# Windowed attention block with MLP, followed by a block-diagonal spectral filter block

A Trainium2 kernel in raw Bass, and a series of changes to it. Each change is traced through the code, then its result is given.

The kernel keeps each engine on its own instruction queue and orders the queues with explicit semaphores. Tensor-engine results go through eight PSUM banks: `bank_order` gives every product a bank and a turn, and each bank has a `bank_full` and a `bank_free` counter that the producer and the readers raise. The attention loop runs `NH + 3` trips, with a first score product for head `n` that finds row maxima and a second one for head `n - 2` whose exponentials the Scalar engine takes. The Sync and Pool queues copy per-head operands into the rotating slots of `qop` and `kop` while later weights are loaded into space that is no longer used. The MLP and the spectral stages follow, with reads of the banks divided between the Scalar and Vector engines, and the result is stored through `out_stored`.

## The inputs

The reference program's inputs, by name, type and shape:

~~~text
x: float32 [4, 16, 16, 192]
L0_conv_ln1_g: float32 [192]
L0_conv_ln1_b: float32 [192]
L0_conv_qkv_w: float32 [192, 576]
L0_conv_qkv_b: float32 [576]
L0_conv_proj_w: float32 [192, 192]
L0_conv_proj_b: float32 [192]
L0_conv_rel_pos_h: float32 [27, 16]
L0_conv_rel_pos_w: float32 [27, 16]
L0_conv_ln2_g: float32 [192]
L0_conv_ln2_b: float32 [192]
L0_conv_fc1_w: float32 [192, 768]
L0_conv_fc1_b: float32 [768]
L0_conv_fc2_w: float32 [768, 192]
L0_conv_fc2_b: float32 [192]
L1_conv_w1: float32 [2, 8, 24, 24]
L1_conv_b1: float32 [2, 8, 24]
L1_conv_w2: float32 [2, 8, 24, 24]
L1_conv_b2: float32 [2, 8, 24]
~~~

## The kernel

This version passes the check below. Parts that the changes do not touch are left out, as marked.

~~~python
from contextlib import ExitStack
import concourse.bass as bass
from concourse import mybir
import numpy as np
F32 = mybir.dt.float32
F32R = mybir.dt.float32r
ALU = mybir.AluOpType
ACT = mybir.ActivationFunctionType
AX = mybir.AxisListType
B, H, W, C = 4, 16, 16, 192
NH, HD, WS = 12, 16, 14
MLP = 768
EPS = 1e-6
CF = C // 2
NT = B * H * W // 128
HH = NH // 2
WIN = WS * WS
HWIN = WIN // 2
GC = B * WIN
QB, QR, QN = GC, GC + 128, GC + 256
PADB = (WS - 2) * WS
PADR = WS * (WS - 2) + (WS - 2) * 2
KB, KPB = GC, GC + 112
KR = KPB + PADB
KPR = KR + 128
KN = KPR + PADR
BIG = 1e30
NB = 8
BS = C // NB
SHRINK = 0.01
NW = 9
CAS = C + 2
def tables():
    t = {}
    t["ident"] = np.eye(128)
    t["mask6"] = np.repeat(np.eye(HH), HD, axis=0)
    t["half4"] = 0.5 * np.repeat(np.eye(NB // 2), BS, axis=0)
    q = np.zeros((128, QN))
    k = np.zeros((128, KN))
    def key(col, kh, kw):
        for part in range(2):
            k[64 + 2 * kh + part, col] = 1
            k[96 + 2 * kw + part, col] = 1
# ... lines 44 to 116 left out
def bank_order():
    count, place = [0] * 8, {}
    def add(key, bank):
        place[key] = (bank, count[bank])
        count[bank] += 1
    turn = [0]
    def rotate(keys):
        for key in keys:
            add(key, turn[0] % 8)
            turn[0] += 1
# ... lines 127 to 163 left out
    rotate([("fb", n) for n in range(4)])
    rotate([("fc", f, p) for f in range(2) for p in range(2)])
    rotate([("m1", f, x, p) for p in range(2) for f in range(2) for x in range(2)])
    rotate([("m2", n) for n in range(3)])
    rotate([("ia", f, n) for n in range(3) for f in range(2)])
# ... lines 169 to 171 left out
def build(nc, a):
    place = bank_order()
    ctx = ExitStack()
    with ctx:
        def sb(name, shape, dt=F32):
            return ctx.enter_context(nc.sbuf_tensor(name, shape, dt))
        def sem(name):
            return ctx.enter_context(nc.semaphore(name))
        bank = [ctx.enter_context(nc.psum_tensor(f"bank{i}", [128, 512], F32)) for i in range(8)]
        bank_full = [sem(f"bank_full{i}") for i in range(8)]
        bank_free = [sem(f"bank_free{i}") for i in range(8)]
        def ps(key):
            return bank[place[key][0]]
        def filled(key):
            return bank_full[place[key][0]]
        def emptied(key):
            return bank_free[place[key][0]]
        def is_full(key):
            return bank_full[place[key][0]], place[key][1] + 1
        def is_read(key):
            return bank_free[place[key][0]], place[key][1] + 1
        def is_free(key):
            return bank_free[place[key][0]], place[key][1]
        ident = sb("ident", [128, 128])
        mask6 = sb("mask6", [CF, HH])
        xt = sb("xt", [128, NT, C])
        ln1 = sb("ln1", [CF, 2, 2])
# ... lines 199 to 204 left out
        f1b = sb("f1b", [128, 6])
        gelu_warm = sb("gelu_warm", [128, 1])
        f1s = sb("f1s", [128, 6])
        stats = sb("stats", [128, 2, NT, 6])
# ... lines 209 to 213 left out
        with ExitStack() as early:
            wqkv = early.enter_context(nc.sbuf_tensor("wqkv", [CF, 2, 3 * C], F32))
            relpos = early.enter_context(nc.sbuf_tensor("relpos", [2 * WS - 1, 2, HH, HD], F32))
        wf1 = sb("wf1", [CF, 2, 2, MLP], F32R)
        wf2 = sb("wf2", [128, 6, C])
        half4 = sb("half4", [CF, NB // 2])
        w12 = sb("w12", [CF, 2, 2, 2, BS])
        b1c = sb("b1c", [CF, 2, 2])
        b20c = sb("b20c", [CF, 2])
        b2r = sb("b2r", [128, 2, C])
        NOP, NOK = 4, 5
        Q_STEPS = [(0, 0), (0, 1), (0, 2)]
        K_STEPS = [(0, 3), (0, 4), (0, 5)]
        R_STEPS = [(1, 0), (1, 1), (1, 2), (1, 3)]
        W_STEPS = [(8, 3), (9, 3), (10, 3), (11, 3)]
        B_STEPS = [(10, 3), (10, 5), (11, 1), (11, 3), (11, 4), (11, 5)]
        AHEAD = 2
        negmax = sb("negmax", [128, 2, 10])
        negmax2 = sb("negmax2", [128, 2, 20])
        maxg = sb("maxg", [16, 2, HWIN], F32R)
        maxw = sb("maxw", [4, 2, 128], F32R)
        def raw(t):
            return t.bitcast(F32)
        ARENA = 33440
        arena = sb("arena", [128, ARENA])
        with ExitStack() as scores:
            qop = scores.enter_context(nc.sbuf_tensor("qop", [128, NOP, QN], F32R))
            kop = scores.enter_context(nc.sbuf_tensor("kop", [128, NOK, KN], F32R))
        with ExitStack() as mlp:
            h2t = mlp.enter_context(nc.sbuf_tensor("h2t", [CF, 2, 2, 1024], F32R))
        later = sb("later", [128, NOP * QN + NOK * KN])
        def layout(*items, at=0):
            views = []
# ... lines 247 to 276 left out
        xn_at = vaug_at + 11 * NH * 32
        wf1_raw, = layout((CF, (2, MLP), F32))
        xn = arena[:, xn_at:xn_at + NT * C].rearrange("p (t c) -> p t c", t=NT)
        rows_at = xn_at + NT * C
# ... lines 281 to 305 left out
        def over(at, rows, a, b):
            return later[0:rows, at:at + a * b].rearrange("p (a b) -> p a b", a=a)
# ... lines 308 to 317 left out
        ibq = arena[:, x1_at:x1_at + 8 * CAS].rearrange("p (j c) -> p j c", j=8)
        y2 = xt
        res = x1n
        x_in = [sem(f"x_in{i}") for i in range(2)]
        small_in = sem("small_in")
# ... lines 323 to 328 left out
        late_in = sem("late_in")
        wf1_in = sem("wf1_in")
        wf1_high = sem("wf1_high")
        wf1_split = sem("wf1_split")
# ... lines 333 to 348 left out
        v_padded = sem("v_padded")
        q_loaded = [sem(f"q_loaded{i}") for i in range(NOP)]
        k_loaded = [sem(f"k_loaded{i}") for i in range(NOK)]
        r_loaded = [sem(f"r_loaded{i}") for i in range(NOP)]
        max_found = sem("max_found")
        max_high = sem("max_high")
# ... lines 355 to 360 left out
        y_stored = sem("y_stored")
        y2_in = sem("y2_in")
        wsum_done = sem("wsum_done")
        wbd_done = sem("wbd_done")
        wps_done = sem("wps_done")
        bsum_done = sem("bsum_done")
        wab_half = sem("wab_half")
        fb_kept = sem("fb_kept")
        ib_kept = sem("ib_kept")
        clipped = sem("clipped")
        shrunk = sem("shrunk")
        out_stored = sem("out_stored")
        xd = a["x"].rearrange("b (t h) w c -> (h w) (b t) c", t=2)
        scratch = a["scratch"]
        sd = scratch.rearrange("b (t h) w c -> (h w) (b t) c", t=2)
        GROUPS = [(0, 2 * WIN), (2 * WIN, 4 * WIN), (GC, QN)]
        def win(t, piece, b0, nb):
            if piece == "G":
                return t[:, b0 * WIN:(b0 + nb) * WIN].rearrange("p (b h w) -> p b h w", b=nb, h=WS)
            if piece == "B":
                return t[:, QB + b0 * 28:QB + (b0 + nb) * 28].rearrange("p (b h w) -> p b h w", b=nb, h=2)
            return t[:, QR + b0 * 32:QR + (b0 + nb) * 32].rearrange("p (b h w) -> p b h w", b=nb, h=H)
        def nat(t, piece, nb):
            v = t.rearrange("p (b h w) -> p b h w", b=nb, h=H)
            return {"G": v[:, :, 0:WS, 0:WS], "B": v[:, :, WS:H, 0:WS], "R": v[:, :, :, WS:W]}[piece]
        def rel_pieces(axis, part, p, t):
            lo, n = 8 * p, min(8, WS - 8 * p)
            g = t[:, 0:GC].rearrange("p (b h w) -> p b h w", b=B, h=WS)
            bt = t[:, QB:QB + 112].rearrange("p (b h w) -> p b h w", b=B, h=2)
# ... lines 390 to 404 left out
        def _(sp):
# ... lines 406 to 413 left out
            for i in range(1, NOK):
                if i < NOP:
                    sp.dma_start(raw(qop[64:128, i]), raw(qop[64:128, 0])).then_inc(rows_copied, 16)
                sp.dma_start(raw(kop[64:128, i]), raw(kop[64:128, 0])).then_inc(rows_copied, 16)
            def second_product_over(h):
                sp.wait_ge(*is_full(("E", h, 4)))
                sp.wait_ge(*is_full(("E", h, 5)))
            def load_q(h):
                f, j = h // HH, h % HH
                if h >= NOP:
                    second_product_over(h - NOP)
                for g in range(3):
                    sp.wait_ge(*is_read(("q", f, g)))
                for part in range(2):
                    src = q2[HD * j:HD * (j + 1), f, part, None, :].to_broadcast([HD, 2, QN])
                    sp.dma_start(raw(qop[32 * part:32 * part + 32, h % NOP]), raw(src)).then_inc(q_loaded[h % NOP], 16)
            def load_k(h):
                f, j = h // HH, h % HH
                if h >= NOK:
                    second_product_over(h - NOK)
                for g in range(3):
                    sp.wait_ge(*is_read(("k", f, g)))
                sp.wait_ge(k_padded, 2 * (f + 1))
                for copy in range(2):
                    sp.dma_start(raw(kop[32 * copy:32 * copy + 32, h % NOK]),
                                 raw(k2[HD * j:HD * (j + 1), f])).then_inc(k_loaded[h % NOK], 16)
            def load_maxima(h):
                sp.wait_ge(*is_read(("mx", h)))
                sp.dma_start(raw(qop[126:128, h % NOP, 0:GC]), raw(maxg[:, h % 2])).then_inc(max_loaded[h % 2], 16)
                sp.dma_start(raw(qop[126:128, h % NOP, QB:QN]), raw(maxw[:, h % 2])).then_inc(max_loaded[h % 2], 16)
            for h in range(NH):
                load_q(h)
                if h == 0:
                    load_k(0)
                if h >= AHEAD:
                    load_maxima(h - AHEAD)
                if h + 1 < NH:
                    load_k(h + 1)
                if h in (HH + 1, HH + 2):
                    for i in range(NOP):
                        sp.wait_ge(r_loaded[i], 32 * len(range(i, HH, NOP)))
                    c = h - HH - 1
                    sp.dma_start(wf1_raw[:, c], a["fc1_w"][CF * c:CF * c + CF]).then_inc(wf1_in, 16)
            for h in range(NH - AHEAD, NH):
                load_maxima(h)
            for n in range(4):
                sp.wait_ge(*is_read(("f2", n)))
                sp.dma_start(sd[:, 2 * n:2 * n + 2], y[:, 2 * n:2 * n + 2]).then_inc(y_stored, 16)
            sp.wait_ge(y_stored, 64)
            sw = scratch.rearrange("b h w c -> (b h) w c")
            sp.dma_start(y2[0:64, :, :], sw[:, 0:8, :]).then_inc(y2_in, 16)
            sp.dma_start(y2[64:128, 0, :], sw[:, 8, :]).then_inc(y2_in, 16)
            sp.dma_start(y2[64:128, 1:8, :], sw[:, W - 1:W // 2:-1, :]).then_inc(y2_in, 16)
            od = a["out"].rearrange("b h w c -> (b h) w c")
            for n in range(4):
                sp.wait_ge(*is_read(("ic", n)))
                sp.dma_start(od[:, 2 * n:2 * n + 2, :], res[0:64, 2 * n:2 * n + 2, :]).then_inc(out_stored, 16)
                if n == 0:
                    sp.dma_start(od[:, 8, :], res[64:128, 0, :]).then_inc(out_stored, 16)
                    sp.dma_start(od[:, W - 1, :], res[64:128, 1, :]).then_inc(out_stored, 16)
                else:
                    sp.dma_start(od[:, W - 2 * n:W - 2 * n - 2:-1, :],
                                 res[64:128, 2 * n:2 * n + 2, :]).then_inc(out_stored, 16)
            sp.wait_ge(out_stored, 16 * 9)
        @block.gpsimd
        def _(pool):
            pool.dma_start(bqkv[:], a["qkv_b"].rearrange("(f p) -> p f", p=CF), allow_slow_non_contiguous=True).then_inc(bqkv_in, 16)
            pool.dma_start(bv[:], a["qkv_b"][2 * C:3 * C].partition_broadcast(128)).then_inc(bv_in, 16)
            nc.gpsimd.memset(mhalf[:], -0.5).then_inc(set_up, 1)
            nc.gpsimd.memset(h1t[:, :, QB + 112:QR], 0.0).then_inc(set_up, 1)
            for f in range(2):
                nc.gpsimd.memset(raw(relc[:, f, :, :, QB + 112:QR]), 0.0).then_inc(set_up, 1)
            nc.gpsimd.memset(negmax[:], 0.0).then_inc(set_up, 1)
            pool.wait_ge(set_up, 5)
            for i in range(2):
                pool.wait_ge(veps_done, i + 1)
                nc.gpsimd.tensor_tensor(rstd[:, 0, 4 * i:4 * i + 4], veps[:, 0, 4 * i:4 * i + 4],
                                        mhalf[:, 0:4], ALU.pow).then_inc(rstd_done, 1)
            def halves(row):
                return row.rearrange("n o -> (n o)").rearrange("(f p) -> p f", p=CF)
# ... lines 494 to 497 left out
                    (ln2[:, :, 0], a["ln2_g"].rearrange("(f p) -> p f", p=CF)),
                    (ln2[:, :, 1], a["ln2_b"].rearrange("(f p) -> p f", p=CF)),
                    (half4[:], a["half4"]),
                    (b20c[:], halves(a["b2"][0])),
                    (b2r[:, 0], a["b2"][0].rearrange("n o -> (n o)").partition_broadcast(128)),
                    (b2r[:, 1], a["b2"][1].rearrange("n o -> (n o)").partition_broadcast(128)),
                    (b1c[:, 0], halves(a["b1"][0])),
                    (b1c[:, 1], halves(a["b1"][1])),
                    (w12[:, 0, 0], a["w1"][0].rearrange("(f n) i o -> (n i) f o", f=2)),
                    (w12[:, 0, 1], a["w1"][1].rearrange("(f n) i o -> (n i) f o", f=2)),
                    (w12[:, 1, 0], a["w2"][0].rearrange("(f n) i o -> (n i) f o", f=2)),
                    (w12[:, 1, 1], a["w2"][1].rearrange("(f n) i o -> (n i) f o", f=2)))
            for dst, src in later_inputs[:12]:
                pool.dma_start(dst, src, allow_slow_non_contiguous=True).then_inc(late_in, 16)
            def pad_k(f):
                pool.wait_ge(*is_read(("k", f, 2)))
                for at, n in ((KPB + 16, PADB - 16), (KPR, PADR)):
                    nc.gpsimd.tensor_copy(k2[:, f, :, at:at + n],
                                          k2[:, f, :, KPB:KPB + 1].to_broadcast([CF, 2, n])).then_inc(k_padded, 1)
            pad_k(0)
            for f in range(2):
                for j in range(HH):
                    h = f * HH + j
                    o = h % NOP
                    if h == 0:
                        pool.wait_ge(rows_copied, 16 * (NOP + NOK - 2))
                    if h >= NOP:
                        pool.wait_ge(*is_full(("E", h - NOP, 4)))
                        pool.wait_ge(*is_full(("E", h - NOP, 5)))
                    for axis in range(2):
                        for p in range(2):
                            pool.wait_ge(*is_read(("rel", f, axis, p)))
                        pool.dma_start(raw(qop[64 + 32 * axis:92 + 32 * axis, o]),
                                       raw(relc[WS * j:WS * (j + 1), f, axis])).then_inc(r_loaded[o], 16)
                    if h == NOP - 1:
                        pad_k(1)
                    if NOP <= h < NOP + 3:
                        dst, src = later_inputs[12 + h - NOP]
                        pool.dma_start(dst, src, allow_slow_non_contiguous=True).then_inc(late_in, 16)
                    if h >= HH:
                        dst, name = ((fw, "fw"), (cas, "cas"), (fg, "fg"), (ig, "ig"), (iw14, "iw14"),
                                     (iw8, "iw8"))[h - HH]
                        pool.dma_start(dst, a[name]).then_inc(tables_in, 16)
            pool.wait_ge(late_in, 15 * 16)
            for t in range(NT):
                nc.gpsimd.tensor_tensor(xt[:, t], xt[:, t], pb[:], ALU.add).then_inc(xpb_done, 1)
            for i in range(2):
                nc.gpsimd.tensor_tensor(wsum[:, i, 0], w12[:, i, 0], w12[:, i, 1], ALU.add).then_inc(wsum_done, 1)
                nc.gpsimd.tensor_tensor(wsum[:, i, 1], w12[:, i, 0], w12[:, i, 1], ALU.subtract).then_inc(wsum_done, 1)
            pool.wait_ge(wsum_done, 4)
# ... lines 548 to 564 left out
        def normalised(eng, key, f, bp, into):
            eng.wait_ge(*is_full(key))
            for piece in "GBR":
                ins = into(win(h1t[:, f], piece, 2 * bp, 2), nat(ps(key)[0:CF, :], piece, 2))
            ins.then_inc(emptied(key), 1)
        def outputs_read(eng, copy, f, bp):
            key = ("oT", f, bp)
            eng.wait_ge(*is_full(key))
            if bp < 2:
                ins = copy(nat(ot[:, f, 512 * bp:512 * bp + 512], "G", 2),
                           ps(key)[0:CF, 0:2 * WIN].rearrange("p (b h w) -> p b h w", b=2, h=WS))
            else:
                copy(nat(ot[:, f], "B", B), ps(key)[0:CF, 0:112].rearrange("p (b h w) -> p b h w", b=B, h=2))
                ins = copy(nat(ot[:, f], "R", B),
                           ps(key)[0:CF, 128:256].rearrange("p (b h w) -> p b h w", b=B, h=H))
            ins.then_inc(emptied(key), 1)
        def fa_read(eng, copy, n, f):
            key = ("fa", n, f)
            eng.wait_ge(*is_full(key))
            src = ps(key)[0:CF, 0:400].rearrange("p (t m) -> p t m", t=2)
            dst = ya[:, f].rearrange("p (m g) -> p m g", m=16)[:, :, 16 * n:16 * n + 16]
            copy(dst.rearrange("p m (t h) -> p t m h", t=2),
                 src[:, :, 0:128].rearrange("p t (m h) -> p t m h", m=16))
            dst = an[:, f].rearrange("p (v g) -> p v g", v=NW)[:, :, 16 * n:16 * n + 16]
            copy(dst.rearrange("p v (t h) -> p t v h", t=2),
                 src[:, :, 128:200].rearrange("p t (v h) -> p t v h", v=NW)).then_inc(emptied(key), 1)
# ... lines 591 to 600 left out
        def pair(key):
            return ps(key)[:, 0:2 * CAS].rearrange("p (j c) -> p j c", j=2)
# ... lines 603 to 610 left out
        def _(act):
# ... lines 612 to 614 left out
            act.dma_start(ln1[:, :, 1], a["ln1_b"].rearrange("(f p) -> p f", p=CF),
                          allow_slow_non_contiguous=True).then_inc(small_in, 16)
            act.dma_start(relpos[:, 0], a["rel_pos_h"][:, None].to_broadcast([2 * WS - 1, HH, HD])).then_inc(rel_in, 16)
            act.dma_start(relpos[:, 1], a["rel_pos_w"][:, None].to_broadcast([2 * WS - 1, HH, HD])).then_inc(rel_in, 16)
            act.dma_start(mask6[:], a["mask6"]).then_inc(rel_in, 16)
            act.wait_ge(small_in, 48)
# ... lines 621 to 627 left out
            def rel_high(f, axis, p):
                key = ("rel", f, axis, p)
                act.wait_ge(*is_full(key))
                for src, dst in rel_pieces(axis, ps(key)[0:84, :], p, relc[:, f, axis, 0]):
                    ins = nc.scalar.copy(dst, src)
                ins.then_inc(r_high, 1)
# ... lines 634 to 648 left out
            def k_high_part(f, g):
                key = ("k", f, g)
                act.wait_ge(*is_full(key))
                dst, src = k_places(key, f, g, 0)
                nc.scalar.activation(dst, src, ACT.Identity, bias=bk4[:, f:f + 1]).then_inc(k_high, 1)
# ... lines 654 to 656 left out
                k_high_part(0, g)
            for n in range(4):
                rel_high(0, *divmod(n, 2))
            for n in range(NH + 3):
                m = n - 2
                for u in range(6):
                    if (n, u) in Q_STEPS:
                        q_high_part(1, Q_STEPS.index((n, u)))
                    if (n, u) in K_STEPS:
                        k_high_part(1, K_STEPS.index((n, u)))
                    if (n, u) in R_STEPS:
                        rel_high(1, *divmod(R_STEPS.index((n, u)), 2))
                    if (n, u) in W_STEPS:
                        c, x = divmod(W_STEPS.index((n, u)), 2)
                        act.wait_ge(wf1_in, 16 * (c + 1))
                        act.wait_ge(late_in, 15 * 16)
                        cols = slice(MLP // 2 * x, MLP // 2 * (x + 1))
                        nc.scalar.activation(wf1[:, 0, c, cols], wf1_raw[:, c, cols], ACT.Identity,
                                             scale=ln2[:, c, 0:1]).then_inc(wf1_high, 1)
                    if u == 1 and 1 <= n <= NH:
                        h = n - 1
                        key = ("mx", h)
                        act.wait_ge(*is_full(key))
                        if h >= 2:
                            act.wait_ge(max_loaded[h % 2], 32 * (h // 2))
                        nc.scalar.copy(maxg[:, h % 2], ps(key)[0:16, 0:HWIN])
                        nc.scalar.copy(maxw[:, h % 2], ps(key)[0:4, 128:256]).then_inc(emptied(key), 1)
                    if 0 <= m < NH:
                        key = ("E", m, u)
# ... lines 686 to 688 left out
                            if m >= 1:
                                act.wait_ge(*is_full(("pvg", m - 1)))
                            nc.scalar.activation(pg[:, u], src[0:HWIN, 0:2 * WIN], ACT.Exp).then_inc(emptied(key), 1)
                        else:
                            if m >= 2:
                                act.wait_ge(*is_full(("pvw", m // 2 - 1)))
                            dst, r0, r1 = (pwb, 112, 84) if u == 4 else (pwr, 128, 96)
                            nc.scalar.activation(dst[0:r0, m % 2, 0:128], src[0:r0, 0:128], ACT.Exp)
                            nc.scalar.activation(dst[0:r1, m % 2, 128:384], src[0:r1, 128:384],
                                                 ACT.Exp).then_inc(emptied(key), 1)
                    if u == 1 and 0 <= m - 1 < NH:
                        key = ("pvg", m - 1)
                        act.wait_ge(*is_full(key))
                        nc.scalar.copy(ev[:, m - 1], ps(key)[:, 0:WIN]).then_inc(emptied(key), 1)
            nc.scalar.activation(gelu_warm[:], negmax[:, 0, 0:1], ACT.Gelu)
            for bp in (2, 0, 1):
                outputs_read(act, nc.scalar.copy, 0, bp)
            act.wait_ge(*is_full("w2T"))
            nc.scalar.copy(w2t.rearrange("p x f c -> p (x f c)"), ps("w2T")[0:CF, 0:4 * CF]).then_inc(emptied("w2T"), 1)
            act.wait_ge(late_in, 15 * 16)
            def h2_high_part(bp):
                for f in range(2):
                    key = ("mT", bp, f)
                    act.wait_ge(*is_full(key))
                    nc.scalar.copy(h2t[:, 0, f, 512 * bp:512 * bp + 512], ps(key)[0:CF, :]).then_inc(h2_high, 1)
            h2_high_part(0)
            act.wait_ge(*is_read("f1c"))
            for n in range(2):
                for m in range(6):
# ... lines 718 to 720 left out
                    act.wait_ge(*is_full(key))
                    nc.scalar.activation(gl[:, m, 512 * n:512 * n + 512], ps(key)[:, :], ACT.Gelu,
                                         bias=f1s[:, m:m + 1]).then_inc(emptied(key), 1)
            for n in range(4):
                fa_read(act, nc.scalar.copy, n, 0)
            for n in range(4):
                key = ("fb", n)
                act.wait_ge(*is_full(key))
                nc.scalar.copy(fbp[:, 2 * n:2 * n + 2], pair(key)[:, :, 0:C]).then_inc(fb_kept, 1)
            for p in range(2):
                for f in range(2):
                    for x in range(2):
                        key = ("m1", f, x, p)
                        act.wait_ge(*is_full(key))
                        c0, c1 = ((0, 252), (252, 576))[p]
# ... lines 736 to 744 left out
        def _(dve):
# ... lines 746 to 777 left out
            for ax in range(2):
# ... lines 779 to 781 left out
                src = bass.AP(tensor=src.tensor, offset=src.offset + WS - 1,
                              ap=[list(src.ap[0]), [1, WS], [0, HH], [-1, WS]])
                nc.vector.tensor_tensor(relw[:, ax].rearrange("p r (j k) -> p r j k", j=HH), src,
                                        mask6[:, None, :, None].to_broadcast([CF, WS, HH, WS]),
                                        ALU.mult).then_inc(emptied(key), 1)
            dve.wait_ge(k_scaled, 3)
# ... lines 788 to 795 left out
            def q_low(f, g):
                key, (c0, c1) = ("q", f, g), GROUPS[g]
                dve.wait_ge(q_high, 3 * f + g + 1)
                nc.vector.scalar_tensor_tensor(q2[:, f, 1, c0:c1], ps(key)[0:CF, 0:c1 - c0], bqkv[:, f:f + 1],
                                               q2[:, f, 0, c0:c1].bitcast(F32), ALU.add,
                                               ALU.subtract).then_inc(emptied(key), 1)
# ... lines 802 to 817 left out
            def values(n):
                key = ("v", n)
                dve.wait_ge(*is_full(key))
                rows, tiles = (HWIN, 2) if n < 4 else ((112, 1), (128, 1))[n - 4]
                t = 2 * n if n < 4 else 4 + n
                nc.vector.tensor_tensor(
                    vaug[0:rows, t:t + tiles, :, 0:HD],
                    ps(key)[0:rows, 0:tiles * C].rearrange("p (t h d) -> p t h d", t=tiles, h=NH),
                    bv[0:rows, None].to_broadcast([rows, tiles, C]).rearrange("p t (h d) -> p t h d", h=NH),
                    ALU.add).then_inc(emptied(key), 1)
# ... lines 828 to 835 left out
            def tokens_g(u, n):
                key = ("eT", u, n)
                over_sums(key, ps(key)[0:HWIN, :].rearrange("p (h b d) -> p h b d", h=4, b=B),
                          rden[:, u, 4 * n:4 * n + 4],
                          on[:, u].rearrange("p b (h d) -> p h b d", h=NH)[:, 4 * n:4 * n + 4])
            def tokens_w(n):
                key, hs = ("wT", n), (8, 4)[n]
                over_sums(key, ps(key)[:, 0:64 * hs].rearrange("p (h g d) -> p h g d", h=hs, g=2),
                          rdenw[:, 8 * n:8 * n + hs],
                          onw.rearrange("p g (h d) -> p h g d", h=NH)[:, 8 * n:8 * n + hs])
# ... lines 846 to 848 left out
            for n in range(NH + 3):
                for u in range(6):
                    if n < NH:
# ... lines 852 to 855 left out
                        rows, cols, width, at = (HWIN, 2, WIN, 2 * u) if u < 4 else (
                            (128, 1, KR - KB, 8), (128, 1, KN - KR, 9))[u - 4]
                        nc.vector.tensor_reduce(negmax[0:rows, n % 2, at:at + cols],
                                                ps(key)[0:rows, 0:cols * width].rearrange("p (t k) -> p t k", t=cols),
                                                AX.X, ALU.max, negate=True).then_inc(emptied(key), 1)
# ... lines 861 to 866 left out
                    if (n, u) in W_STEPS:
                        c, x = divmod(W_STEPS.index((n, u)), 2)
                        dve.wait_ge(wf1_high, W_STEPS.index((n, u)) + 1)
                        cols = slice(MLP // 2 * x, MLP // 2 * (x + 1))
                        nc.vector.scalar_tensor_tensor(wf1[:, 1, c, cols], wf1_raw[:, c, cols], ln2[:, c, 0:1],
                                                       wf1[:, 0, c, cols].bitcast(F32), ALU.mult,
                                                       ALU.subtract).then_inc(wf1_split, 1)
# ... lines 874 to 885 left out
                if n < NH:
                    dve.wait_ge(*is_read(("S", n, 4)))
                    dve.wait_ge(*is_read(("S", n, 5)))
                    if n >= 2:
                        dve.wait_ge(*is_full(("mx", n - 2)))
                    whole, parts = negmax[:, n % 2], negmax2[:, n % 2]
                    nc.vector.tensor_copy(parts[:, 0:8].bitcast(F32R), whole[:, 0:8])
                    nc.vector.tensor_copy(parts[:, 16:18].bitcast(F32R), whole[:, 8:10]).then_inc(max_high, 1)
# ... lines 894 to 903 left out
            def residual(n):
                key = ("pr", n)
                dve.wait_ge(*is_full(key))
                nc.vector.tensor_tensor(x1[:, 2 * n:2 * n + 2], ps(key)[:, 0:2 * C].rearrange("p (t c) -> p t c", t=2),
                                        xt[:, 2 * n:2 * n + 2], ALU.add).then_inc(emptied(key), 1)
            def x1_normalised(i):
                dve.wait_ge(rstd_done, 3 + i)
                for t in range(4 * i, 4 * i + 4):
                    ins = nc.vector.tensor_scalar(x1n[:, t], x1[:, t], mv[:, 1, t, 0:1], rstd[:, 1, t:t + 1],
                                                  ALU.subtract, ALU.mult)
                ins.then_inc(x1n_done, 1)
# ... lines 915 to 941 left out
            dve.wait_ge(*is_read(("pr", 3)))
            norm_stats(1, 1, x1)
            x1_normalised(1)
            h2_low_part(1)
            dve.wait_ge(x1b_done, NT)
            for n in range(4):
                key = ("f2", n)
                dve.wait_ge(*is_full(key))
                nc.vector.tensor_tensor(y[:, 2 * n:2 * n + 2], ps(key)[:, 0:2 * C].rearrange("p (t c) -> p t c", t=2),
                                        x1b[:, 2 * n:2 * n + 2], ALU.add).then_inc(emptied(key), 1)
            for n in range(4):
                fa_read(dve, nc.vector.tensor_copy, n, 1)
            for n in range(4):
                key = ("fb", n)
                dve.wait_ge(fb_kept, n + 1)
                nc.vector.tensor_copy(fbf[:, 2 * n:2 * n + 2], pair(key)[:, :, C:0:-1]).then_inc(emptied(key), 1)
            for f in range(2):
                for p, (c0, c1) in enumerate(((0, 512), (512, 576))):
                    key = ("fc", f, p)
                    dve.wait_ge(*is_full(key))
                    nc.vector.tensor_copy(dk[:, f, c0:c1], ps(key)[0:CF, 0:c1 - c0]).then_inc(emptied(key), 1)
            for n in range(3):
                key = ("m2", n)
                dve.wait_ge(*is_full(key))
                rows, tiles = (126, 2) if n < 2 else (72, 1)
                t = slice(2 * n, 2 * n + tiles)
                nc.vector.tensor_tensor(sm[0:rows, t], ps(key)[0:rows, 0:tiles * C].rearrange("p (t c) -> p t c", t=tiles),
                                        bs[0:rows, None].to_broadcast([rows, tiles, C]), ALU.add).then_inc(emptied(key), 1)
                dve.wait_ge(*is_read(key))
                nc.vector.tensor_scalar(sc[0:rows, t], sm[0:rows, t], -SHRINK, SHRINK, ALU.max,
                                        ALU.min).then_inc(clipped, 1)
                dve.wait_ge(clipped, n + 1)
                nc.vector.tensor_tensor(ss[0:rows, t], sm[0:rows, t], sc[0:rows, t], ALU.subtract).then_inc(shrunk, 1)
            for n in range(3):
                ia_read(dve, nc.vector.tensor_copy, n, 1)
            for n in (1, 3):
                key = ("ib", n)
                dve.wait_ge(*is_full(key))
                nc.vector.tensor_copy(ibq[:, 2 * n:2 * n + 2], pair(key)).then_inc(emptied(key), 1)
            dve.wait_ge(y2_in, 3 * 16)
            for n in range(4):
                key = ("ic", n)
                dve.wait_ge(*is_full(key))
                nc.vector.scalar_tensor_tensor(res[:, 2 * n:2 * n + 2],
                                               ps(key)[:, 0:2 * C].rearrange("p (t c) -> p t c", t=2),
                                               1.0 / (B * H * W * C), y2[:, 2 * n:2 * n + 2], ALU.mult,
                                               ALU.add).then_inc(emptied(key), 1)
        @block.tensor
        def _(pe):
            mm = nc.tensor.matmul
            pe.wait_ge(small_in, 48)
            for bp in range(2):
                pe.wait_ge(xn_done, bp + 1)
                for f in range(2):
# ... lines 996 to 1018 left out
            def values(n):
                key = ("v", n)
                pe.wait_ge(*is_free(key))
                spans = [(HWIN * (2 * n + t), HWIN) for t in range(2)] if n < 4 else [((QB, 112), (QR, 128))[n - 4]]
                for t, (c0, rows) in enumerate(spans):
                    for c in range(2):
                        ins = mm(ps(key)[0:rows, C * t:C * t + C], h1t[:, c, c0:c0 + rows], wqkv[:, c, 2 * C:3 * C],
                                 start=c == 0, stop=c == 1)
                ins.then_inc(filled(key), 1)
            def product(name, f, g):
                key, (c0, c1), x = (name, f, g), GROUPS[g], "qk".index(name)
                pe.wait_ge(*is_free(key))
                if name == "k":
                    pe.wait_ge(k_scaled, 3)
                for c in range(2):
                    pe.wait_ge(*is_read(("hT", min(g, 1), c)))
                for c in range(2):
                    ins = mm(ps(key)[0:CF, 0:c1 - c0], wqkv[:, c, C * x + CF * f:C * x + CF * f + CF],
                             h1t[:, c, c0:c1], start=c == 0, stop=c == 1)
                ins.then_inc(filled(key), 1)
            for name in "qk":
                for g in range(3):
                    product(name, 0, g)
            for n in range(4):
                rel(0, *divmod(n, 2))
            for n in range(6):
                values(n)
            def bias_through_fc1(m):
                if m == 0:
                    pe.wait_ge(wf1_in, 32)
                    pe.wait_ge(late_in, 15 * 16)
                    pe.wait_ge(*is_free("f1c"))
                for c in range(2):
                    ins = mm(ps("f1c")[:, m:m + 1], wf1_raw[:, c, 128 * m:128 * m + 128], ln2[:, c, 1:2],
                             start=c == 0, stop=c == 1)
                if m == 5:
                    ins.then_inc(filled("f1c"), 1)
            def maxima(h):
                o = h % NOP
                for u in range(6):
                    key = ("S", h, u)
                    if u == 0:
                        pe.wait_ge(q_loaded[o], 32 * (h // NOP + 1))
                        pe.wait_ge(r_loaded[o], 32 * (h // NOP + 1))
                        pe.wait_ge(k_loaded[h % NOK], 32 * (h // NOK + 1))
                    pe.wait_ge(*is_free(key))
# ... lines 1065 to 1075 left out
            def shifted(h):
                o = h % NOP
                for u in range(6):
                    key = ("E", h, u)
# ... lines 1080 to 1123 left out
            def max_rows(h):
                key = ("mx", h)
                pe.wait_ge(*is_free(key))
                pe.wait_ge(max_split, h + 1)
                nc.tensor.transpose(ps(key)[0:16, 0:HWIN], negmax2[0:HWIN, h % 2, 0:16], ident[0:HWIN, 0:HWIN])
                nc.tensor.transpose(ps(key)[0:4, 128:256], negmax2[:, h % 2, 16:20], ident[:]).then_inc(filled(key), 1)
# ... lines 1130 to 1145 left out
            pe.wait_ge(rows_set, 2)
            pe.wait_ge(rows_copied, 16 * (NOP + NOK - 2))
            for n in range(NH + 3):
                m = n - 2
                first = maxima(n) if n < NH else None
                second = shifted(m) if 0 <= m < NH else None
                for u in range(6):
# ... lines 1153 to 1158 left out
                    if (n, u) in R_STEPS:
                        rel(1, *divmod(R_STEPS.index((n, u)), 2))
                    if (n, u) in B_STEPS:
                        bias_through_fc1(B_STEPS.index((n, u)))
                    if u == 1 and 1 <= n <= NH:
                        max_rows(n - 1)
# ... lines 1165 to 1276 left out
            for n in range(4):
                key = ("fb", n)
                pe.wait_ge(*is_free(key))
                for t in range(2):
                    for f in range(2):
                        j = 2 * n + t
                        ins = mm(ps(key)[:, CAS * t:CAS * t + CAS], ya[:, f, 128 * j:128 * j + 128], cas[:, f],
                                 start=f == 0, stop=f == 1)
                ins.then_inc(filled(key), 1)
            for f in range(2):
                for p, js in enumerate((range(0, 7), range(7, 8))):
                    key = ("fc", f, p)
                    pe.wait_ge(*is_free(key))
                    for j in js:
                        pe.wait_ge(*is_read(("fb", j // 2)))
                        n, c0 = (128, 0) if j == 0 else (64, (64 * (j + 1)) % 512)
                        at = 0 if j == 0 else 256
                        mm(ps(key)[0:CF, c0:c0 + n], fbp[:, j, CF * f:CF * f + CF], fg[:, at:at + n],
                           start=True, stop=False)
                        ins = mm(ps(key)[0:CF, c0:c0 + n], fbf[:, j, CF * f:CF * f + CF], fg[:, at + n:at + 2 * n],
                                 start=False, stop=True)
                    ins.then_inc(filled(key), 1)
            for p in range(2):
                for f in range(2):
                    for i in range(2):
                        pe.wait_ge(*is_read(("fc", f, i)))
                    for x in range(2):
                        key = ("m1", f, x, p)
                        pe.wait_ge(*is_free(key))
                        k, nk = (t[:, f].rearrange("p (v g) -> p v g", v=NW) for t in (dk, an))
                        def tiles(t):
                            return t[:, :, 28 * p:28 * p + 28].rearrange("p v (t g) -> p t v g", t=2)
                        for i, (w, v) in enumerate(((0, (k, nk)[x]), (1, (nk, k)[x]))):
                            ins = mm(ps(key)[0:CF, 0:252], wbd[:, 0, w, f], tiles(v), start=i == 0, stop=i == 1)
                        if p == 1:
                            for i, (w, v) in enumerate(((0, (k, nk)[x]), (1, (nk, k)[x]))):
                                ins = mm(ps(key)[0:CF, 252:324], wbd[:, 0, w, f], v[:, :, 56:64],
                                         start=i == 0, stop=i == 1)
                        ins.then_inc(filled(key), 1)
            pe.wait_ge(*is_read("w2p"))
            for n in range(3):
                key = ("m2", n)
                pe.wait_ge(*is_free(key))
                for f in range(2):
                    for x in range(2):
                        pe.wait_ge(*is_read(("m1", f, x, min(n, 1))))
                for t in range(2 if n < 2 else 1):
                    g0, g1 = 14 * (2 * n + t), min(14 * (2 * n + t) + 14, 64)
                    rows = NW * (g1 - g0)
                    for f in range(2):
                        for x in range(2):
                            lhs = o1[:, x, f, NW * g0:NW * g1]
                            ins = mm(ps(key)[0:rows, C * t + CF * f:C * t + CF * f + CF], lhs, wab[:, x, f],
                                     start=x == 0, stop=x == 1)
                ins.then_inc(filled(key), 1)
            for n in range(3):
                pe.wait_ge(shrunk, n + 1)
                for f in range(2):
                    key = ("ia", f, n)
                    pe.wait_ge(*is_free(key))
# ... lines 1337 to 1365 left out
_INS = {"x": "x", "L0_conv_ln1_g": "ln1_g", "L0_conv_ln1_b": "ln1_b", "L0_conv_qkv_w": "qkv_w",
        "L0_conv_qkv_b": "qkv_b", "L0_conv_proj_w": "proj_w", "L0_conv_proj_b": "proj_b",
        "L0_conv_rel_pos_h": "rel_pos_h", "L0_conv_rel_pos_w": "rel_pos_w", "L0_conv_ln2_g": "ln2_g",
        "L0_conv_ln2_b": "ln2_b", "L0_conv_fc1_w": "fc1_w", "L0_conv_fc1_b": "fc1_b", "L0_conv_fc2_w": "fc2_w",
        "L0_conv_fc2_b": "fc2_b", "L1_conv_w1": "w1", "L1_conv_b1": "b1", "L1_conv_w2": "w2", "L1_conv_b2": "b2"}
def kernel(**inputs):
# ... lines 1372 to 1376 left out
    for name, v in {**given, **tables()}.items():
        arrays[f"in_{name}"] = v
        aps[name] = nc.dram_tensor(f"in_{name}", v.shape, mybir.dt.from_np(v.dtype), kind="ExternalInput").ap()
    aps["scratch"] = nc.dram_tensor("scratch", (B, H, W, C), F32, kind="Internal").ap()
    aps["out"] = nc.dram_tensor("out_dram", (B, H, W, C), F32, kind="ExternalOutput").ap()
# ... lines 1382 to 1385 left out
~~~

## The check

Each version is built for the chip and then run in the instruction-level simulator with its race detector on. The run must end, and the outputs must be finite and agree with the reference within bounds. A version can fail by a data race (a PSUM bank conflict among them), a semaphore race, a deadlock, NaN or inf, wrong values, a read of memory that it has not written, or a refusal by the build. The simulator fills memory that was never written with NaN and refuses most reads of bytes that still belong to an earlier tile.

## Change 1, to the kernel above

~~~diff
--- before.py
+++ after.py
@@ -1045,7 +1045,7 @@
                 values(n)
             def bias_through_fc1(m):
                 if m == 0:
-                    pe.wait_ge(wf1_in, 32)
+                    pe.wait_ge(wf1_in, 16)
                     pe.wait_ge(late_in, 15 * 16)
                     pe.wait_ge(*is_free("f1c"))
                 for c in range(2):
~~~

The change lowers from 32 to 16 the count of `wf1_in` that the Tensor engine awaits before the first matmuls of `bias_through_fc1`. Two things are to be checked: whether both halves of `wf1_raw` have landed, by this wait or by another that orders it, before those matmuls read them, and whether a `wf1_in` count of 16 stands for the whole first load while the second shares the semaphore.

`B_STEPS` begins at `(10, 3)`, in trip 10 of the Tensor engine. In trip 9 that engine ran `maxima(9)`, whose first step waits for `q_loaded[1]` at 32 × (9 // 4 + 1) = 96. Heads 1, 5 and 9 put two transfers each on that semaphore, 6 × 16 = 96, so 96 is its full count. The Sync queue issues `load_q(9)` in pass 9, behind the two `wf1_raw` loads of passes 7 and 8.

Each `wf1_raw` half spans 96 partitions, and `load_q` pairs 32 destination partitions with 16 source rows. By the Trainium skill, "DMA: Bandwidth & Descriptors", both shapes use all 16 engines, and an engine's increment lands only after every earlier write of that engine. With `q_loaded[1]` at 96, both halves have therefore landed.

`wf1_in` receives 16 from each load, and alone a count of 16 could mix increments of the two. Those 32 increments are also earlier writes of the same engines, so the semaphore already stands at 32. The lowered wait decides nothing.

Verdict: it passes the check.

Result: the version passed the check.

## Change 2, to the kernel above

~~~diff
--- before.py
+++ after.py
@@ -668,7 +668,7 @@
                         rel_high(1, *divmod(R_STEPS.index((n, u)), 2))
                     if (n, u) in W_STEPS:
                         c, x = divmod(W_STEPS.index((n, u)), 2)
-                        act.wait_ge(wf1_in, 16 * (c + 1))
+                        act.wait_ge(wf1_in, 16)
                         act.wait_ge(late_in, 15 * 16)
                         cols = slice(MLP // 2 * x, MLP // 2 * (x + 1))
                         nc.scalar.activation(wf1[:, 0, c, cols], wf1_raw[:, c, cols], ACT.Identity,
~~~

The change makes the Scalar engine wait for 16 on `wf1_in` at all four `W_STEPS`, where the last two awaited 32. Two things are to be checked: whether `wf1_raw[:, 1]` has landed before the activations with `c` equal to 1 read it into `wf1`, and whether the Vector engine's `scalar_tensor_tensor`, which waits only on `wf1_high`, is ordered after that same load.

The steps with `c` equal to 1 are `(10, 3)` and `(11, 3)`. At `(10, 1)` the Scalar engine waits for `("mx", 9)` to be full. The Tensor engine fills it in `max_rows(9)`, in its trip 10, after `maxima(9)` of trip 9 waited for `q_loaded[1]` at 96. That is the whole count of heads 1, 5 and 9, two transfers of 16 each.

The Sync queue issues `load_q(9)` in pass 9, after the load of `wf1_raw[:, 1]` in pass 8. That load has 96 partitions and `load_q` has 32 against 16 rows, so each uses 16 engines. The Trainium skill, "DMA: Bandwidth & Descriptors", states that an engine's increment lands only after its earlier writes. `wf1_raw[:, 1]` has therefore landed before `(10, 3)`, whatever count of `wf1_in` is asked for.

For the same steps the Vector engine waits for `wf1_high` at 3 and 4. Each increment belongs to an activation that read the same `cols` of `wf1_raw`, and the Scalar queue runs them in order. The `scalar_tensor_tensor` thus follows the load through that activation.

Verdict: it passes the check.

Result: the version passed the check.

## Change 3, on top of change 1

~~~diff
--- before.py
+++ after.py
@@ -226,7 +226,7 @@
         K_STEPS = [(0, 3), (0, 4), (0, 5)]
         R_STEPS = [(1, 0), (1, 1), (1, 2), (1, 3)]
         W_STEPS = [(8, 3), (9, 3), (10, 3), (11, 3)]
-        B_STEPS = [(10, 3), (10, 5), (11, 1), (11, 3), (11, 4), (11, 5)]
+        B_STEPS = [(10, 2), (10, 4), (10, 5), (11, 2), (11, 4), (11, 5)]
         AHEAD = 2
         negmax = sb("negmax", [128, 2, 10])
         negmax2 = sb("negmax2", [128, 2, 20])
@@ -449,11 +449,10 @@
                     load_maxima(h - AHEAD)
                 if h + 1 < NH:
                     load_k(h + 1)
-                if h in (HH + 1, HH + 2):
+                if h == HH + 1:
                     for i in range(NOP):
                         sp.wait_ge(r_loaded[i], 32 * len(range(i, HH, NOP)))
-                    c = h - HH - 1
-                    sp.dma_start(wf1_raw[:, c], a["fc1_w"][CF * c:CF * c + CF]).then_inc(wf1_in, 16)
+                    sp.dma_start(wf1_raw, a["fc1_w"].rearrange("(f p) n -> p f n", f=2)).then_inc(wf1_in, 16)
             for h in range(NH - AHEAD, NH):
                 load_maxima(h)
             for n in range(4):
@@ -509,13 +508,11 @@
                     (w12[:, 1, 1], a["w2"][1].rearrange("(f n) i o -> (n i) f o", f=2)))
             for dst, src in later_inputs[:12]:
                 pool.dma_start(dst, src, allow_slow_non_contiguous=True).then_inc(late_in, 16)
-            def pad_k(f):
+            for f in range(2):
                 pool.wait_ge(*is_read(("k", f, 2)))
                 for at, n in ((KPB + 16, PADB - 16), (KPR, PADR)):
                     nc.gpsimd.tensor_copy(k2[:, f, :, at:at + n],
                                           k2[:, f, :, KPB:KPB + 1].to_broadcast([CF, 2, n])).then_inc(k_padded, 1)
-            pad_k(0)
-            for f in range(2):
                 for j in range(HH):
                     h = f * HH + j
                     o = h % NOP
@@ -529,8 +526,6 @@
                             pool.wait_ge(*is_read(("rel", f, axis, p)))
                         pool.dma_start(raw(qop[64 + 32 * axis:92 + 32 * axis, o]),
                                        raw(relc[WS * j:WS * (j + 1), f, axis])).then_inc(r_loaded[o], 16)
-                    if h == NOP - 1:
-                        pad_k(1)
                     if NOP <= h < NOP + 3:
                         dst, src = later_inputs[12 + h - NOP]
                         pool.dma_start(dst, src, allow_slow_non_contiguous=True).then_inc(late_in, 16)
@@ -668,7 +663,7 @@
                         rel_high(1, *divmod(R_STEPS.index((n, u)), 2))
                     if (n, u) in W_STEPS:
                         c, x = divmod(W_STEPS.index((n, u)), 2)
-                        act.wait_ge(wf1_in, 16 * (c + 1))
+                        act.wait_ge(wf1_in, 16)
                         act.wait_ge(late_in, 15 * 16)
                         cols = slice(MLP // 2 * x, MLP // 2 * (x + 1))
                         nc.scalar.activation(wf1[:, 0, c, cols], wf1_raw[:, c, cols], ACT.Identity,
@@ -953,7 +948,7 @@
                 fa_read(dve, nc.vector.tensor_copy, n, 1)
             for n in range(4):
                 key = ("fb", n)
-                dve.wait_ge(fb_kept, n + 1)
+                dve.wait_ge(*is_full(key))
                 nc.vector.tensor_copy(fbf[:, 2 * n:2 * n + 2], pair(key)[:, :, C:0:-1]).then_inc(emptied(key), 1)
             for f in range(2):
                 for p, (c0, c1) in enumerate(((0, 512), (512, 576))):
@@ -1288,6 +1283,7 @@
                     key = ("fc", f, p)
                     pe.wait_ge(*is_free(key))
                     for j in js:
+                        pe.wait_ge(fb_kept, j // 2 + 1)
                         pe.wait_ge(*is_read(("fb", j // 2)))
                         n, c0 = (128, 0) if j == 0 else (64, (64 * (j + 1)) % 512)
                         at = 0 if j == 0 else 256
~~~

The change merges the `wf1_raw` loads, shifts `B_STEPS`, moves the second half's key padding later, and lets the Vector engine read `fb` banks without awaiting `fb_kept`, which the Tensor engine now awaits. Two things are to be checked: whether the copies into `fbp` and `fbf` never access one `fb` bank at the same time, and whether the merged load has landed before every read of `wf1_raw`.

For each `n` the Tensor engine fills bank `("fb", n)` and raises `filled(key)` once. The Scalar engine waits for `is_full(key)` and copies `pair(key)[:, :, 0:C]` into `fbp`. The Vector engine now also waits only for `is_full(key)` before it copies `pair(key)[:, :, C:0:-1]` into `fbf`. One increment releases both, and both reads cover 128 partitions of the same bank.

The added `pe.wait_ge(fb_kept, j // 2 + 1)` stands on the Tensor queue before the `fc` matmuls. It orders those after the Scalar copy, but it does not order the two copies against each other. The Trainium skill, "PSUM — Partial Sum Buffer", makes two engines on one bank and quadrant at once a collision, reads against reads included.

The merged load is one transfer, so 16 is the whole of `wf1_in`. The Scalar activations and `bias_through_fc1` both wait for 16, and the Vector engine follows through `wf1_high`. That place holds. The two unordered reads of an `fb` bank are the data race.

Verdict: it fails with a data race.

Result: the version failed with a data race.

~~~text
PsumBankConflict: PSUM bank conflict (core 0): Activation READ(bank5) and the earlier DVE READ(bank5) both use PSUM bank 5, partitions 0-31, and nothing orders them: the earlier instruction is DVE instruction #278 and engine Activation is only synchronized with DVE instructions through #277. Two engines may not access one 2048-byte PSUM bank within the same 32-partition quadrant at the same time, reads included and whether or not their bytes overlap (here partitions 0-127 on DVE and 0-127 on Activation): the bank is one single-ported RAM per partition and the hardware does not arbitrate. On trn2 the NEFF runs to completion and NRT reports TRAINIUM_NC_ERROR_TYPE_PSUM_COLLISION (NRT_EXEC_COMPLETED_WITH_ERR, code 1004), a colliding read can return corrupted data and a colliding Activation or DVE write is mostly dropped; measured for every pairing of a PE write, an Activation read or write and a DVE read or write in one block, clean across quadrants and across banks. Order the two with a semaphore wait, or put them on different banks. (neuron-cc's scheduler fences such pairs, in a pass concourse does not run; Tile serializes the accesses to each PSUM bank.)
[cut]
~~~

## Change 4, on top of change 1

~~~diff
--- before.py
+++ after.py
@@ -226,7 +226,7 @@
         K_STEPS = [(0, 3), (0, 4), (0, 5)]
         R_STEPS = [(1, 0), (1, 1), (1, 2), (1, 3)]
         W_STEPS = [(8, 3), (9, 3), (10, 3), (11, 3)]
-        B_STEPS = [(10, 3), (10, 5), (11, 1), (11, 3), (11, 4), (11, 5)]
+        B_STEPS = [(10, 2), (10, 4), (10, 5), (11, 2), (11, 4), (11, 5)]
         AHEAD = 2
         negmax = sb("negmax", [128, 2, 10])
         negmax2 = sb("negmax2", [128, 2, 20])
@@ -449,11 +449,10 @@
                     load_maxima(h - AHEAD)
                 if h + 1 < NH:
                     load_k(h + 1)
-                if h in (HH + 1, HH + 2):
+                if h == HH + 1:
                     for i in range(NOP):
                         sp.wait_ge(r_loaded[i], 32 * len(range(i, HH, NOP)))
-                    c = h - HH - 1
-                    sp.dma_start(wf1_raw[:, c], a["fc1_w"][CF * c:CF * c + CF]).then_inc(wf1_in, 16)
+                    sp.dma_start(wf1_raw, a["fc1_w"].rearrange("(f p) n -> p f n", f=2)).then_inc(wf1_in, 16)
             for h in range(NH - AHEAD, NH):
                 load_maxima(h)
             for n in range(4):
@@ -463,18 +462,15 @@
             sw = scratch.rearrange("b h w c -> (b h) w c")
             sp.dma_start(y2[0:64, :, :], sw[:, 0:8, :]).then_inc(y2_in, 16)
             sp.dma_start(y2[64:128, 0, :], sw[:, 8, :]).then_inc(y2_in, 16)
-            sp.dma_start(y2[64:128, 1:8, :], sw[:, W - 1:W // 2:-1, :]).then_inc(y2_in, 16)
+            for j in range(1, 8):
+                sp.dma_start(y2[64:128, j, :], sw[:, W - j, :]).then_inc(y2_in, 16)
             od = a["out"].rearrange("b h w c -> (b h) w c")
             for n in range(4):
                 sp.wait_ge(*is_read(("ic", n)))
                 sp.dma_start(od[:, 2 * n:2 * n + 2, :], res[0:64, 2 * n:2 * n + 2, :]).then_inc(out_stored, 16)
-                if n == 0:
-                    sp.dma_start(od[:, 8, :], res[64:128, 0, :]).then_inc(out_stored, 16)
-                    sp.dma_start(od[:, W - 1, :], res[64:128, 1, :]).then_inc(out_stored, 16)
-                else:
-                    sp.dma_start(od[:, W - 2 * n:W - 2 * n - 2:-1, :],
-                                 res[64:128, 2 * n:2 * n + 2, :]).then_inc(out_stored, 16)
-            sp.wait_ge(out_stored, 16 * 9)
+                for j in (2 * n, 2 * n + 1):
+                    sp.dma_start(od[:, W - j if j else 8, :], res[64:128, j, :]).then_inc(out_stored, 16)
+            sp.wait_ge(out_stored, 16 * 12)
         @block.gpsimd
         def _(pool):
             pool.dma_start(bqkv[:], a["qkv_b"].rearrange("(f p) -> p f", p=CF), allow_slow_non_contiguous=True).then_inc(bqkv_in, 16)
@@ -509,13 +505,11 @@
                     (w12[:, 1, 1], a["w2"][1].rearrange("(f n) i o -> (n i) f o", f=2)))
             for dst, src in later_inputs[:12]:
                 pool.dma_start(dst, src, allow_slow_non_contiguous=True).then_inc(late_in, 16)
-            def pad_k(f):
+            for f in range(2):
                 pool.wait_ge(*is_read(("k", f, 2)))
                 for at, n in ((KPB + 16, PADB - 16), (KPR, PADR)):
                     nc.gpsimd.tensor_copy(k2[:, f, :, at:at + n],
                                           k2[:, f, :, KPB:KPB + 1].to_broadcast([CF, 2, n])).then_inc(k_padded, 1)
-            pad_k(0)
-            for f in range(2):
                 for j in range(HH):
                     h = f * HH + j
                     o = h % NOP
@@ -529,8 +523,6 @@
                             pool.wait_ge(*is_read(("rel", f, axis, p)))
                         pool.dma_start(raw(qop[64 + 32 * axis:92 + 32 * axis, o]),
                                        raw(relc[WS * j:WS * (j + 1), f, axis])).then_inc(r_loaded[o], 16)
-                    if h == NOP - 1:
-                        pad_k(1)
                     if NOP <= h < NOP + 3:
                         dst, src = later_inputs[12 + h - NOP]
                         pool.dma_start(dst, src, allow_slow_non_contiguous=True).then_inc(late_in, 16)
@@ -668,7 +660,7 @@
                         rel_high(1, *divmod(R_STEPS.index((n, u)), 2))
                     if (n, u) in W_STEPS:
                         c, x = divmod(W_STEPS.index((n, u)), 2)
-                        act.wait_ge(wf1_in, 16 * (c + 1))
+                        act.wait_ge(wf1_in, 16)
                         act.wait_ge(late_in, 15 * 16)
                         cols = slice(MLP // 2 * x, MLP // 2 * (x + 1))
                         nc.scalar.activation(wf1[:, 0, c, cols], wf1_raw[:, c, cols], ACT.Identity,
@@ -978,7 +970,7 @@
                 key = ("ib", n)
                 dve.wait_ge(*is_full(key))
                 nc.vector.tensor_copy(ibq[:, 2 * n:2 * n + 2], pair(key)).then_inc(emptied(key), 1)
-            dve.wait_ge(y2_in, 3 * 16)
+            dve.wait_ge(y2_in, 9 * 16)
             for n in range(4):
                 key = ("ic", n)
                 dve.wait_ge(*is_full(key))
@@ -1288,6 +1280,7 @@
                     key = ("fc", f, p)
                     pe.wait_ge(*is_free(key))
                     for j in js:
+                        pe.wait_ge(fb_kept, j // 2 + 1)
                         pe.wait_ge(*is_read(("fb", j // 2)))
                         n, c0 = (128, 0) if j == 0 else (64, (64 * (j + 1)) % 512)
                         at = 0 if j == 0 else 256
~~~

The change merges the `wf1_raw` loads, shifts `B_STEPS`, moves the second key padding later, splits the reversed `y2` and output transfers by column, and adds a Tensor-engine wait on `fb_kept`. Two things are to be checked: whether `k_padded` reaches 4 without `load_k` and the Pool queue waiting on each other, and whether the `y2_in` and `out_stored` counts and columns match the transfers issued.

`load_k` first asks for `k_padded` at 4 for head 6, in Sync pass 5. The Pool queue pads `f` = 1 after its row loads for heads 0 to 5, and the last of these awaits `("E", 1, 4)` and `("E", 1, 5)`. With `m = n - 2` those belong to trip 3. That trip needs query and key rows through head 3 and maxima through head 1, which Sync issues by pass 3. `K_STEPS` puts the Scalar reads of `("k", 1, g)` in trip 0. Nothing the padding needs stands behind pass 5, so its two increments bring `k_padded` to 4.

The `y2` loads number 1 + 1 + 7 = 9, and the wait is `9 * 16`. Column `j` takes `W - j`, 15 down to 9, beside column 8 in slot 0. The stores number three per `n`, 12 in all, against `16 * 12`, with the same columns.

The merged `wf1_raw` load raises 16, the count both waits ask. The Vector engine still awaits `fb_kept` before it empties an `fb` bank, so the Tensor engine's added wait asks for nothing new.

Verdict: it passes the check.

Result: the version passed the check.

## Change 5, on top of change 4

~~~diff
--- before.py
+++ after.py
@@ -468,9 +468,13 @@
             for n in range(4):
                 sp.wait_ge(*is_read(("ic", n)))
                 sp.dma_start(od[:, 2 * n:2 * n + 2, :], res[0:64, 2 * n:2 * n + 2, :]).then_inc(out_stored, 16)
-                for j in (2 * n, 2 * n + 1):
-                    sp.dma_start(od[:, W - j if j else 8, :], res[64:128, j, :]).then_inc(out_stored, 16)
-            sp.wait_ge(out_stored, 16 * 12)
+                if n == 0:
+                    sp.dma_start(od[:, 8, :], res[64:128, 0, :]).then_inc(out_stored, 16)
+                    sp.dma_start(od[:, W - 1, :], res[64:128, 1, :]).then_inc(out_stored, 16)
+                else:
+                    sp.dma_start(od[:, W - 2 * n:W - 2 * n - 2:-1, :],
+                                 res[64:128, 2 * n:2 * n + 2, :]).then_inc(out_stored, 16)
+            sp.wait_ge(out_stored, 16 * 9)
         @block.gpsimd
         def _(pool):
             pool.dma_start(bqkv[:], a["qkv_b"].rearrange("(f p) -> p f", p=CF), allow_slow_non_contiguous=True).then_inc(bqkv_in, 16)
@@ -970,7 +974,7 @@
                 key = ("ib", n)
                 dve.wait_ge(*is_full(key))
                 nc.vector.tensor_copy(ibq[:, 2 * n:2 * n + 2], pair(key)).then_inc(emptied(key), 1)
-            dve.wait_ge(y2_in, 9 * 16)
+            dve.wait_ge(y2_in, 3 * 16)
             for n in range(4):
                 key = ("ic", n)
                 dve.wait_ge(*is_full(key))
@@ -1280,7 +1284,6 @@
                     key = ("fc", f, p)
                     pe.wait_ge(*is_free(key))
                     for j in js:
-                        pe.wait_ge(fb_kept, j // 2 + 1)
                         pe.wait_ge(*is_read(("fb", j // 2)))
                         n, c0 = (128, 0) if j == 0 else (64, (64 * (j + 1)) % 512)
                         at = 0 if j == 0 else 256
~~~

The change regroups the reversed output stores into fewer transfers, lowers the final `out_stored` count and the `y2_in` count, and removes the Tensor engine's wait on `fb_kept`. Two things are to be checked: whether the Vector engine's `y2_in` count covers every load that fills `y2` before `res` is computed, and whether the remaining wait on the `fb` banks orders the writes of `fbp` before the `fc` matmuls.

The version it starts from fills `y2` with nine transfers: `y2[0:64, :, :]`, `y2[64:128, 0, :]`, and seven from `for j in range(1, 8):`. Each adds 16 to `y2_in`, 144 in all, and Sync issues them back to back with no wait between. The diff leaves those lines alone and lowers the Vector engine's wait to `3 * 16`.

The count of 48 can then be reached by the first three transfers or by increments of later ones, since all nine may be in flight together. Even if the first three supply it, columns 2 to 7 of `y2[64:128]` are not covered, and `res` for `n` = 1 already reads columns 2 and 3. Those unordered reads are the same fault's second face. The ambiguous wait precedes them and is met first.

The `fb` place holds: `dve.wait_ge(fb_kept, n + 1)` still precedes the copy that raises `emptied(key)`, so `is_read(("fb", j // 2))` also covers `fbp`. The stores number 4 + 2 + 3 = 9, matching `16 * 9`. The wait on `y2_in` is a semaphore race.

Verdict: it fails with a semaphore race.

Result: the version failed with a semaphore race.

~~~text
SemaphoreRace: DVE (I-1514) waits for semaphore $169 y2_in >= 48, which can be met by SP (I-279) (incremented it to 16), SP (I-280) (incremented it to 32), SP (I-281) (incremented it to 48) and also by SP (I-285) (incremented it to 112), SP (I-286) (incremented it to 128), SP (I-287) (incremented it to 144): on hardware the wait may pass after either.
~~~

## Change 6, on top of change 4

~~~diff
--- before.py
+++ after.py
@@ -462,8 +462,7 @@
             sw = scratch.rearrange("b h w c -> (b h) w c")
             sp.dma_start(y2[0:64, :, :], sw[:, 0:8, :]).then_inc(y2_in, 16)
             sp.dma_start(y2[64:128, 0, :], sw[:, 8, :]).then_inc(y2_in, 16)
-            for j in range(1, 8):
-                sp.dma_start(y2[64:128, j, :], sw[:, W - j, :]).then_inc(y2_in, 16)
+            sp.dma_start(y2[64:128, 1:8, :], sw[:, W - 1:W // 2:-1, :]).then_inc(y2_in, 16)
             od = a["out"].rearrange("b h w c -> (b h) w c")
             for n in range(4):
                 sp.wait_ge(*is_read(("ic", n)))
@@ -692,7 +691,6 @@
                         key = ("pvg", m - 1)
                         act.wait_ge(*is_full(key))
                         nc.scalar.copy(ev[:, m - 1], ps(key)[:, 0:WIN]).then_inc(emptied(key), 1)
-            nc.scalar.activation(gelu_warm[:], negmax[:, 0, 0:1], ACT.Gelu)
             for bp in (2, 0, 1):
                 outputs_read(act, nc.scalar.copy, 0, bp)
             act.wait_ge(*is_full("w2T"))
@@ -970,7 +968,7 @@
                 key = ("ib", n)
                 dve.wait_ge(*is_full(key))
                 nc.vector.tensor_copy(ibq[:, 2 * n:2 * n + 2], pair(key)).then_inc(emptied(key), 1)
-            dve.wait_ge(y2_in, 9 * 16)
+            dve.wait_ge(y2_in, 3 * 16)
             for n in range(4):
                 key = ("ic", n)
                 dve.wait_ge(*is_full(key))
@@ -1280,7 +1278,6 @@
                     key = ("fc", f, p)
                     pe.wait_ge(*is_free(key))
                     for j in js:
-                        pe.wait_ge(fb_kept, j // 2 + 1)
                         pe.wait_ge(*is_read(("fb", j // 2)))
                         n, c0 = (128, 0) if j == 0 else (64, (64 * (j + 1)) % 512)
                         at = 0 if j == 0 else 256
@@ -1289,11 +1286,11 @@
                         ins = mm(ps(key)[0:CF, c0:c0 + n], fbf[:, j, CF * f:CF * f + CF], fg[:, at + n:at + 2 * n],
                                  start=False, stop=True)
                     ins.then_inc(filled(key), 1)
-            for p in range(2):
-                for f in range(2):
-                    for i in range(2):
-                        pe.wait_ge(*is_read(("fc", f, i)))
-                    for x in range(2):
+            for f in range(2):
+                for p in range(2):
+                    pe.wait_ge(*is_read(("fc", f, p)))
+                for x in range(2):
+                    for p in range(2):
                         key = ("m1", f, x, p)
                         pe.wait_ge(*is_free(key))
                         k, nk = (t[:, f].rearrange("p (v g) -> p v g", v=NW) for t in (dk, an))
@@ -1306,13 +1303,14 @@
                                 ins = mm(ps(key)[0:CF, 252:324], wbd[:, 0, w, f], v[:, :, 56:64],
                                          start=i == 0, stop=i == 1)
                         ins.then_inc(filled(key), 1)
+            for f in range(2):
+                for x in range(2):
+                    for p in range(2):
+                        pe.wait_ge(*is_read(("m1", f, x, p)))
             pe.wait_ge(*is_read("w2p"))
             for n in range(3):
                 key = ("m2", n)
                 pe.wait_ge(*is_free(key))
-                for f in range(2):
-                    for x in range(2):
-                        pe.wait_ge(*is_read(("m1", f, x, min(n, 1))))
                 for t in range(2 if n < 2 else 1):
                     g0, g1 = 14 * (2 * n + t), min(14 * (2 * n + t) + 14, 64)
                     rows = NW * (g1 - g0)
~~~

The change restores one reversed `y2` load with its `y2_in` count, drops the `gelu_warm` activation and the Tensor engine's `fb_kept` wait, and reorders the `m1` matmuls and their waits. Two things are to be checked: whether the new `m1` order agrees with the bank turns of `bank_order` and the order of its readers, and whether `fbp` is written before the `fc` matmuls read it.

`bank_order` gives `m1` eight consecutive turns modulo 8, so its eight keys lie in eight distinct banks. The eight turns before belong to four `fb` and four `fc` keys; `m1` with `p` = 0 follows `fb`, and with `p` = 1 it follows `("fc", f, x)`. The new loop awaits both `fc` reads of its `f` before that `f`'s matmuls, and `is_free(key)` covers each bank. No `m1` key awaits the reader of another, so the Scalar engine's order over `p`, `f`, `x` closes no circle. All eight reads are awaited before `m2`, which covers every column of `o1` it takes.

The Scalar copy into `fbp` raises `fb_kept`. The Vector engine waits for `n + 1` of it before the copy into `fbf`, and that copy alone raises `emptied(key)`. The Tensor engine still waits for `is_read(("fb", j // 2))` before the `fc` matmuls, so both buffers are written.

The `y2` loads are three again, 48 against `3 * 16`, and columns 15 to 9 fill slots 1 to 7. The dropped `gelu_warm` activation raised no semaphore.

Verdict: it passes the check.

Result: the version passed the check.
